# A change to a kernel

A Trainium2 kernel in Tile for eight cores. Each change is traced through the code before it is run; then its result is given, and at the end why.

## The reference

~~~python
import numpy as np
import jax
import jax.numpy as jnp
def _softmax(x, axis=-1):
    return jax.nn.softmax(x, axis=axis)
def _gelu(x):
    return jax.nn.gelu(x, approximate=True)
def _silu(x):
    return jax.nn.silu(x)
def _sigmoid(x):
    return jax.nn.sigmoid(x)
def _layernorm(x, axis=-1, eps=1e-05):
    m = jnp.mean(x, axis=axis, keepdims=True)
    v = jnp.var(x, axis=axis, keepdims=True)
    return (x - m) / jnp.sqrt(v + eps)
def _scatter_add(tgt, idx, src, axis=0):
    return tgt.at[idx].add(src)
def _segment_sum(src, seg, n):
    return jax.ops.segment_sum(src, seg, n)
kernel_name = 'mk_macaron_d1_jaxref_r8_000ea0'
def setup_float32(seed: int=0):
    np.random.seed(seed)
    _w = jnp.asarray
    def _L0_attn_setup():
        import jax, jax.numpy as jnp
        import numpy as np
        N_HEADS = 16
        def _rope_tables(seq_len, head_dim, dtype=jnp.float32):
            pos = jnp.arange(seq_len, dtype=jnp.float32)[:, None]
            exps = -jnp.arange(0, head_dim, 2, dtype=jnp.float32) / head_dim
            thetas = jnp.repeat(jnp.power(10000.0, exps), 2)
            angles = pos * thetas[None, :]
            return (jnp.cos(angles).astype(dtype), jnp.sin(angles).astype(dtype))
        def _apply_rope(x, cos, sin):
            x_even = x[..., 0::2]
            x_odd = x[..., 1::2]
            x_rot = jnp.stack((-x_odd, x_even), axis=-1).reshape(x.shape)
            return x * cos[None, :, None, :] + x_rot * sin[None, :, None, :]
        key = jax.random.key(0)
        ks = jax.random.split(key, 5)
        B, S, E = (2, 256, 256)
        scale = 1.0 / np.sqrt(E)
        return {'x': jax.random.normal(ks[0], (B, S, E), dtype=jnp.float32), 'Wq': jax.random.normal(ks[1], (E, E), dtype=jnp.float32) * scale, 'bq': jnp.zeros((E,), dtype=jnp.float32), 'Wk': jax.random.normal(ks[2], (E, E), dtype=jnp.float32) * scale, 'bk': jnp.zeros((E,), dtype=jnp.float32), 'Wv': jax.random.normal(ks[3], (E, E), dtype=jnp.float32) * scale, 'bv': jnp.zeros((E,), dtype=jnp.float32), 'Wo': jax.random.normal(ks[4], (E, E), dtype=jnp.float32) * scale, 'bo': jnp.zeros((E,), dtype=jnp.float32)}
    _L0_attn_in = _L0_attn_setup()
    def _L0_ffn_setup():
        import jax, jax.numpy as jnp
        import numpy as np
        B, S, D, H = (4, 256, 256, 1024)
        def fwht(x):
            orig_shape = x.shape
            n = orig_shape[-1]
            x = x.reshape(-1, n)
            h = 1
            while h < n:
                xb = x.reshape(-1, n // (2 * h), 2, h)
                a = xb[:, :, 0, :]
                b = xb[:, :, 1, :]
                x = jnp.stack([a + b, a - b], axis=2).reshape(-1, n)
                h *= 2
            scale = jnp.asarray(1.0 / np.sqrt(n), dtype=x.dtype)
            return (x * scale).reshape(orig_shape)
        key = jax.random.key(0)
        kx, k1, k2, k3 = jax.random.split(key, 4)
        x = jax.random.normal(kx, (B, S, D), dtype=jnp.float32)
        W1 = jax.random.normal(k1, (H, D), dtype=jnp.float32) * (1.0 / np.sqrt(D))
        W2 = jax.random.normal(k2, (D, H), dtype=jnp.float32) * (1.0 / np.sqrt(H))
        W3 = jax.random.normal(k3, (H, D), dtype=jnp.float32) * (1.0 / np.sqrt(D))
        return {'x': x, 'W1': W1, 'W2': W2, 'W3': W3}
    _L0_ffn_in = _L0_ffn_setup()
    _d = {'L0_attn_x': _L0_attn_in['x'], 'L0_attn_Wq': _L0_attn_in['Wq'], 'L0_attn_bq': _L0_attn_in['bq'], 'L0_attn_Wk': _L0_attn_in['Wk'], 'L0_attn_bk': _L0_attn_in['bk'], 'L0_attn_Wv': _L0_attn_in['Wv'], 'L0_attn_bv': _L0_attn_in['bv'], 'L0_attn_Wo': _L0_attn_in['Wo'], 'L0_attn_bo': _L0_attn_in['bo'], 'L0_ffn_W1': _L0_ffn_in['W1'], 'L0_ffn_W2': _L0_ffn_in['W2'], 'L0_ffn_W3': _L0_ffn_in['W3']}
    _x0 = _d['L0_attn_x']
    _d['L0_attn_x'] = jax.random.normal(jax.random.fold_in(jax.random.key(0), 1), (4, 1024, 256), dtype=_x0.dtype)
    del _x0
    return _d
def reference_float32(L0_attn_x, L0_attn_Wq, L0_attn_bq, L0_attn_Wk, L0_attn_bk, L0_attn_Wv, L0_attn_bv, L0_attn_Wo, L0_attn_bo, L0_ffn_W1, L0_ffn_W2, L0_ffn_W3):
    def _L0_attn_ref(x, Wq, bq, Wk, bk, Wv, bv, Wo, bo):
        import jax, jax.numpy as jnp
        import numpy as np
        N_HEADS = 16
        def _rope_tables(seq_len, head_dim, dtype=jnp.float32):
            pos = jnp.arange(seq_len, dtype=jnp.float32)[:, None]
            exps = -jnp.arange(0, head_dim, 2, dtype=jnp.float32) / head_dim
            thetas = jnp.repeat(jnp.power(10000.0, exps), 2)
            angles = pos * thetas[None, :]
            return (jnp.cos(angles).astype(dtype), jnp.sin(angles).astype(dtype))
        def _apply_rope(x, cos, sin):
            x_even = x[..., 0::2]
            x_odd = x[..., 1::2]
            x_rot = jnp.stack((-x_odd, x_even), axis=-1).reshape(x.shape)
            return x * cos[None, :, None, :] + x_rot * sin[None, :, None, :]
        B, S, E = x.shape
        H = N_HEADS
        D = E // H
        cos, sin = _rope_tables(S, D, x.dtype)
        q = (x @ Wq + bq).reshape(B, S, H, D)
        k = (x @ Wk + bk).reshape(B, S, H, D)
        v = (x @ Wv + bv).reshape(B, S, H, D)
        q = _apply_rope(q, cos, sin)
        k = _apply_rope(k, cos, sin)
        scores = jnp.einsum('bshd,bthd->bhst', q, k) / jnp.sqrt(jnp.asarray(D, x.dtype))
        causal = jnp.triu(jnp.ones((S, S), dtype=bool), k=1)
        scores = jnp.where(causal[None, None], -jnp.inf, scores)
        attn = jax.nn.softmax(scores, axis=-1)
        out = jnp.einsum('bhst,bthd->bshd', attn, v).reshape(B, S, E)
        return out @ Wo + bo
    def _L0_ffn_ref(x, W1, W2, W3):
        import jax, jax.numpy as jnp
        import numpy as np
        B, S, D, H = (4, 256, 256, 1024)
        def fwht(x):
            orig_shape = x.shape
            n = orig_shape[-1]
            x = x.reshape(-1, n)
            h = 1
            while h < n:
                xb = x.reshape(-1, n // (2 * h), 2, h)
                a = xb[:, :, 0, :]
                b = xb[:, :, 1, :]
                x = jnp.stack([a + b, a - b], axis=2).reshape(-1, n)
                h *= 2
            scale = jnp.asarray(1.0 / np.sqrt(n), dtype=x.dtype)
            return (x * scale).reshape(orig_shape)
        up_gate = jnp.einsum('bsd,hd->bsh', x, W1)
        up_lin = jnp.einsum('bsd,hd->bsh', x, W3)
        hidden = jax.nn.silu(up_gate) * up_lin
        hidden = fwht(hidden)
        out = jnp.einsum('bsh,dh->bsd', hidden, W2)
        return out
    x = L0_attn_x
    x = x + 0.5 * _L0_ffn_ref(_layernorm(x, axis=-1), L0_ffn_W1, L0_ffn_W2, L0_ffn_W3)
    x = x + _L0_attn_ref(_layernorm(x, axis=-1), L0_attn_Wq, L0_attn_bq, L0_attn_Wk, L0_attn_bk, L0_attn_Wv, L0_attn_bv, L0_attn_Wo, L0_attn_bo)
    x = x + 0.5 * _L0_ffn_ref(_layernorm(x, axis=-1), L0_ffn_W1, L0_ffn_W2, L0_ffn_W3)
    return x
_drawn_inputs = setup_float32
def setup_float32(seed=0):
    import zlib
    import numpy as np
    out = dict(_drawn_inputs(seed))
    spreads = {'L0_attn_bq': (0.0, 0.799),
     'L0_attn_bk': (0.0, 0.8),
     'L0_attn_bv': (0.0, 0.1),
     'L0_attn_bo': (0.0, 0.1)}
    factors = {}
    for name, (base, spread) in spreads.items():
        noise = np.random.default_rng([zlib.crc32(name.encode()), seed]).standard_normal(out[name].shape)
        drawn = base * np.exp(spread * noise) if base else spread * noise
        out[name] = jnp.asarray(drawn.astype(out[name].dtype))
    for name, factor in factors.items():
        out[name] = (out[name] * factor).astype(out[name].dtype)
    return out
def setup_inputs():
    return {k: jnp.asarray(v).astype(jnp.bfloat16) for k, v in setup_float32(0).items()}
def reference(**inputs):
    out = reference_float32(**{k: v.astype(jnp.float32) for k, v in inputs.items()})
    return jax.tree.map(lambda v: v.astype(jnp.bfloat16), out)
~~~

## The kernel

This version passes the check below.

~~~python
import contextlib
import ml_dtypes
import numpy as np
import concourse.bass as bass
import concourse.tile as tile
from concourse import mybir
from concourse.libnrt import PhysicalAddress
from concourse.replica_groups import get_dma_mask_from_physical, logical_to_physical_core_id
BF = mybir.dt.bfloat16
F32 = mybir.dt.float32
I32 = mybir.dt.int32
AF = mybir.ActivationFunctionType
OP = mybir.AluOpType
AX = mybir.AxisListType
POOL = mybir.EngineType.Pool
SP = mybir.EngineType.SP
PE = mybir.EngineType.PE
ACT = mybir.EngineType.Activation
NU = 4
BOUND = 240.0
PLAN = ["F2 F2", "F2 Q1 Q1 Q1", "F2 F2", "F3 F2 F3", "F3 F3 Q0 Q2", "Q2 Q2 F3", "F3 B0", "B0 B0", "B0 B0 Q1", "Q3 Q3",
        "Q3 B0", "B0 B1", "B1 B1 Q2", "B1 B1", "B1 Q3", "B1", "B2", "B2 B2", "B2 B2", "B2"]
def input_shard_spec():
    return {
        "L0_attn_x": (("core_a", "core_b"), None, None),
        "L0_attn_Wq": (None, "hbm"),
        "L0_attn_Wk": (None, "hbm"),
        "L0_attn_Wv": (None, "hbm"),
        "L0_ffn_W2": (("core_a", "core_b", "hbm"), None),
        "L0_attn_bq": ("hbm",),
        "L0_attn_bk": ("hbm",),
    }
def _split(mask, n):
    bits = [e for e in range(16) if mask >> e & 1]
    k = len(bits) // n
    return [sum(1 << e for e in bits[i * k:(i + 1) * k]) for i in range(n)]
class Route:
    def __init__(self, arm):
        self.rank = arm.logical % 8
        base = arm.logical - self.rank
        self.ph = [logical_to_physical_core_id(base + r, arm.node_id_4, trn_type="TRN2") for r in range(8)]
    def dst(self, r):
        pa = PhysicalAddress.from_phys(self.ph[r])
        return dict(rid=pa.rid, pnc=pa.pnc)
    def mask(self, r):
        return get_dma_mask_from_physical(self.ph[self.rank], self.ph[r])
    def pairs(self):
        free, got = 0xFFFF, {}
        for to in sorted(range(8), key=lambda t: (bin(self.mask(t)).count("1"), t)):
            m = _split(self.mask(to) & free, bin(self.mask(to) & free).count("1") // 2)[0]
            free &= ~m
            got[to] = m
        return got
def _consts():
    ident = np.eye(128, dtype=np.float32)
    r = np.arange(128)
    strip = (r[:, None] // 32) == (r[None, :] // 32)
    same = (r[:, None] % 16) == (r[None, :] % 16)
    dup = (strip & same).astype(np.float32)
    d0 = dup * ((r % 32) < 16)[None, :]
    had = np.array([[1.0]])
    while had.shape[0] < 128:
        had = np.block([[had, had], [had, -had]])
    had = had / 128.0
    cmask = np.where(r[None, :] <= r[:, None], 0.0, -1e30)
    sones = np.zeros((128, 4))
    sones[r, r // 32] = 1.0
    db = (strip & (r[:, None] % 32 == 16)).astype(np.float32)
    small = np.concatenate([ident, dup, had, d0, cmask, db, sones], axis=1)
    pos = np.arange(1024, dtype=np.float32)[None, :]
    ex = (-np.arange(0, 16, 2, dtype=np.float32) / 16.0).astype(np.float32)
    th = np.repeat(np.power(np.float32(10000.0), ex), 2).astype(np.float32)
    ang = pos * th[:, None]
    cs = np.concatenate([np.cos(ang), np.sin(ang)], axis=0)
    cs = np.tile(cs, (4, 1))
    cols = np.zeros((128, 2), np.float32)
    cols[:, 0] = (r % 32) < 16
    cols[:, 1] = (r % 32) == 16
    return small.astype(ml_dtypes.bfloat16), cs.astype(ml_dtypes.bfloat16), cols
def kernel(tc, ins, outs):
    nc = tc.nc
    V, S, P, T = nc.vector, nc.scalar, nc.gpsimd, nc.tensor
    out = outs[0]
    pre = "L0_attn_"
    small_np, cs_np, cols_np = _consts()
    small_d = nc.inline_tensor(small_np, name="k_small")
    cs_d = nc.inline_tensor(cs_np, name="k_cs")
    cols_d = nc.inline_tensor(cols_np, name="k_cols")
    with contextlib.ExitStack() as ctx:
        sb = ctx.enter_context(tc.tile_pool(name="sb", bufs=1))
        wk = ctx.enter_context(tc.tile_pool(name="wk", bufs=3))
        pS = ctx.enter_context(tc.tile_pool(name="pS", bufs=5, space=bass.MemoryType.PSUM))
        pA = ctx.enter_context(tc.tile_pool(name="pA", bufs=1, space=bass.MemoryType.PSUM))
        pM = ctx.enter_context(tc.tile_pool(name="pM", bufs=2, space=bass.MemoryType.PSUM))
        def sbt(shape, dt, name):
            return sb.tile(shape, dt, name=name)
        def bank(shape, dt, name, wide):
            return (pS if wide else pM).tile(shape, dt, name=name, tag="s" if wide else "m")
        small = sbt([128, 772], BF, "small")
        ident, dup, had, d0m, cmask, db = (small[:, 128 * i:128 * i + 128] for i in range(6))
        sones = small[:, 768:772]
        xs = sbt([128, NU, 256], BF, "xs")
        w1n = sbt([128, 8, 256], BF, "w1n")
        w3n = sbt([128, 8, 256], BF, "w3n")
        w2n = sbt([32, 1024], BF, "w2n")
        wqn = sbt([128, 2, 128], BF, "wqn")
        wkn = sbt([128, 2, 128], BF, "wkn")
        wvn = sbt([128, 2, 128], BF, "wvn")
        won = sbt([128, 2, 256], BF, "won")
        wos = sbt([128, 2, 2, 256], BF, "wos")
        bqn = sbt([1, 2, 128], BF, "bqn")
        bvn = sbt([128, 2], BF, "bvn")
        bon = sbt([1, 256], BF, "bon")
        cs = sbt([128, 1024], BF, "cs")
        cols = sbt([128, 2], F32, "cols")
        P.memset(wos[:], 0.0)
        h = nc.sync.partition_id() % 2
        xb = ins[pre + "x"][0].rearrange("(u h p) d -> h p u d", u=NU, h=2, p=128)
        nc.scalar.dma_start(out=small[:], in_=small_d[:, :])
        nc.sync.dma_start(out=xs[:], in_=xb[bass.ds(h, 1)].rearrange("h p u d -> (h p) u d"))
        w1v = ins["L0_ffn_W1"].rearrange("(a p) d -> p a d", p=128)
        w3v = ins["L0_ffn_W3"].rearrange("(a p) d -> p a d", p=128)
        nc.scalar.dma_start(out=w1n[:, 0:4], in_=w1v[:, 0:4])
        nc.sync.dma_start(out=w3n[:, 0:4], in_=w3v[:, 0:4])
        nc.scalar.dma_start(out=w2n[:], in_=ins["L0_ffn_W2"][:, :])
        nc.sync.dma_start(out=w1n[:, 4:8], in_=w1v[:, 4:8])
        nc.sync.dma_start(out=w3n[:, 4:8], in_=w3v[:, 4:8])
        for t, n in ((wqn, "Wq"), (wkn, "Wk"), (wvn, "Wv")):
            nc.sync.dma_start(out=t[:], in_=ins[pre + n].rearrange("(k p) e -> p k e", p=128))
        nc.sync.dma_start(out=bqn[:, 0], in_=ins[pre + "bq"].rearrange("(o c) -> o c", o=1))
        nc.sync.dma_start(out=bqn[:, 1], in_=ins[pre + "bk"].rearrange("(o c) -> o c", o=1))
        nc.sync.dma_start(out=cs[:], in_=cs_d[:, :])
        nc.sync.dma_start(out=won[:], in_=ins[pre + "Wo"].rearrange("(k p) e -> p k e", p=128))
        nc.sync.dma_start(out=bon[:], in_=ins[pre + "bo"].rearrange("(o c) -> o c", o=1))
        nc.sync.dma_start(out=bvn[:], in_=ins[pre + "bv"].rearrange("(k p) -> p k", p=128))
        wov = ins[pre + "Wo"].rearrange("(s j e) d -> j e s d", s=4, j=4)
        for j in range(4):
            nc.sync.dma_start(out=wos[32 * j:32 * j + 16].rearrange("e a g d -> e (a g) d"), in_=wov[j])
        nc.sync.dma_start(out=cols[:], in_=cols_d[:, :])
        ones = sbt([128, 128], BF, "ones")
        P.memset(ones[:], 1.0)
        onesf = sbt([128, 1], F32, "onesf")
        P.memset(onesf[:], 1.0)
        zeros = sbt([128, 512], BF, "zeros")
        P.memset(zeros[:], 0.0)
        mhalf = sbt([128, NU], F32, "mhalf")
        P.memset(mhalf[:], -0.5)
        Vt = sbt([128, 2 * NU, 8, 32], BF, "Vt")
        P.memset(Vt[:], 0.0)
        P.memset(Vt[:, :, :, 16], 1.0)
        cv = sbt([128, 256], BF, "cv")
        P.memset(cv[:], 0.0)
        nrm = sbt([128, NU], F32, "nrm")
        P.memset(nrm[:], 0.0)
        mneg = sbt([128, 2, 2, 4, 32], BF, "mneg")
        P.memset(mneg[:], 0.0)
        xt2 = [sbt([128, 2, 2, 128], BF, f"xt2_{u}") for u in range(NU)]
        aT = [[sbt([128, 2, 2, 128], BF, f"aT{w}_{u}") for u in range(NU)] for w in range(2)]
        gat = [[sbt([128, 8, 256], BF, f"gat{w}_{u}") for u in range(NU)] for w in range(2)]
        w2T = sbt([128, 8, 8, 32], BF, "w2T")
        fall = sbt([1, 8], F32, "fall")
        SX, SA, SG, SW, SF, SA2, SG2 = 0, NU, 2 * NU, 3 * NU, 3 * NU + 1, 3 * NU + 2, 3 * NU + 3
        cc = ctx.enter_context(tc.collective(
            replica_groups=[list(range(8))], sems=3 * NU + 4,
            shared_outs=[t[:] for t in xt2 + aT[0] + aT[1] + gat[0] + gat[1]] + [w2T[:], fall[:]]))
        def swap_halves(src_of, dst_of, sem, acq):
            for arm in tc.SwitchCoreId([POOL]):
                r = Route(arm)
                me, pr = r.rank % 2, r.rank ^ 1
                m = _split(r.mask(pr), 2)
                cc.remote_dma_fused([
                    bass.RemoteDMATransfer(
                        dma_engine_mask=m[i], srcs=[src_of(to % 2)],
                        dsts=[bass.Dst(dst_of(me), write_sem=cc.sems[sem].sem, **r.dst(to))])
                    for i, to in enumerate((pr, r.rank))])
            if acq is not None:
                cc.wait_inc(cc.sems[sem], 16, acquire=[acq], expected_ns=1500)
        def gather_all(src, dst_of, sem, acq):
            for arm in tc.SwitchCoreId([POOL]):
                r = Route(arm)
                cc.remote_dma_fused([
                    bass.RemoteDMATransfer(
                        dma_engine_mask=m, srcs=[src],
                        dsts=[bass.Dst(dst_of(r.rank), write_sem=cc.sems[sem].sem, **r.dst(to))])
                    for to, m in r.pairs().items()])
            cc.wait_inc(cc.sems[sem], 16, acquire=[acq], expected_ns=2500)
        def norm_stats(src, n, name):
            st = wk.tile([128, n, 6], F32, name=name + "st", tag="st")
            mv = wk.tile([128, n, 2], F32, name=name + "mv", tag="mv")
            rs = wk.tile([128, n], F32, name=name + "rs", tag="rs")
            for i in range(n):
                V.bn_stats(out=st[:, i], in_=src(i))
                V.bn_aggr(out=mv[:, i], in_=st[:, i])
            ve = wk.tile([128, n], F32, name=name + "ve", tag="ve")
            V.tensor_scalar(out=ve[:], in0=mv[:, :, 1], scalar1=1e-5, scalar2=None, op0=OP.add)
            P.tensor_tensor(out=rs[:], in0=ve[:], in1=mhalf[:, 0:n], op=OP.pow)
            return mv, rs
        def normalize(dst, src, mv, rs, i):
            V.tensor_scalar(out=dst, in0=src, scalar1=mv[:, i, 0:1], scalar2=rs[:, i:i + 1],
                            op0=OP.subtract, op1=OP.mult)
        def transpose2(dst, src, wide):
            tp = bank([128, 2, 128], BF, "tp", wide)
            for k in range(2):
                T.transpose(out=tp[:, k], in_=src[:, k * 128:(k + 1) * 128], identity=ident)
            V.tensor_copy(out=dst, in_=tp[:])
        w1T = sbt([128, 2, 1024], BF, "w1T")
        w3T = sbt([128, 2, 1024], BF, "w3T")
        x1T = [sbt([128, 2, 128], BF, f"x1T_{u}") for u in range(NU)]
        wqs = sbt([128, 2, 8, 32], BF, "wqs")
        wks = sbt([128, 2, 8, 32], BF, "wks")
        bs = sbt([1, 2, 8, 32], BF, "bs")
        bcol = sbt([128, 4], F32, "bcol")
        x1 = sbt([128, NU, 256], F32, "x1")
        x2 = sbt([128, NU, 256], F32, "x2")
        def prep_ln():
            mv1, rs1 = norm_stats(lambda i: xs[:, i], NU, "n1")
            for u in range(NU):
                xh = wk.tile([128, 256], BF, name="xh", tag="xh")
                normalize(xh[:], xs[:, u], mv1, rs1, u)
                transpose2(x1T[u][:], xh[:], True)
        def prep_w13(i):
            for wn, wT in ((w1n, w1T), (w3n, w3T)):
                for k in range(2):
                    tp = bank([128, 512], BF, "wtp", True)
                    for a in range(4):
                        T.transpose(out=tp[:, a * 128:(a + 1) * 128], in_=wn[:, 4 * i + a, k * 128:(k + 1) * 128], identity=ident)
                    (S.copy if k else V.tensor_copy)(out=wT[:, k, i * 512:(i + 1) * 512], in_=tp[:])
        def prep_w2():
            tp = bank([128, 8, 32], BF, "wtp2", True)
            for a in range(8):
                T.transpose(out=tp[:, a], in_=w2n[:, a * 128:(a + 1) * 128], identity=ident[0:32, 0:32])
            cur = sbt([128, 8, 32], BF, "w2b")
            V.tensor_copy(out=cur[:], in_=tp[:])
            for st in range(3):
                nxt = sbt([128, 8, 32], BF, f"w2b{st}")
                a = cur[:].rearrange("p (m two s) d -> p m two (s d)", two=2, s=1 << st)
                b = nxt[:].rearrange("p (m two s) d -> p m two (s d)", two=2, s=1 << st)
                V.tensor_tensor(out=b[:, :, 0], in0=a[:, :, 0], in1=a[:, :, 1], op=OP.add)
                V.tensor_tensor(out=b[:, :, 1], in0=a[:, :, 0], in1=a[:, :, 1], op=OP.subtract)
                cur = nxt
            tp = bank([128, 8, 32], F32, "wtp3", True)
            T.matmul(out=tp[:], lhsT=had, rhs=cur[:], start=True, stop=True)
            w2o = sbt([128, 8, 32], BF, "w2o")
            V.tensor_copy(out=w2o[:], in_=tp[:])
            gather_all(w2o[:], lambda r: w2T[:, r], SW, w2T[:])
        def prep_qk():
            for dst, src in ((wqs, wqn), (wks, wkn), (bs, bqn)):
                d = dst[:].rearrange("p k h e -> p (k h) e")
                s = src[:].rearrange("p k (h e) -> p (k h) e", e=16)
                P.tensor_copy(out=d[:, :, 0:16], in_=s)
                P.tensor_scalar(out=d[:, :, 16:32:2], in0=s[:, :, 1:16:2], scalar1=-1.0, scalar2=None, op0=OP.mult)
                P.tensor_copy(out=d[:, :, 17:32:2], in_=s[:, :, 0:16:2])
        def prep_bias():
            bp = bank([128, 512], F32, "bp", True)
            bsf = bs[:].rearrange("p k (g j) e -> p (k g) (j e)", g=2)
            for i in range(4):
                T.matmul(out=bp[:, i:i + 1], lhsT=bsf[:, i], rhs=ones[0:1, 0:1], start=True, stop=True)
            V.tensor_copy(out=bcol[:], in_=bp[:, 0:4])
            cp = bank([1, 256], F32, "cp", True)
            for k in range(2):
                T.matmul(out=cp[:], lhsT=bvn[:, k:k + 1], rhs=won[:, k], start=k == 0, stop=k == 1)
            V.tensor_tensor(out=cv[0:1, :], in0=cp[:], in1=bon[:], op=OP.add)
        def ffn(xT, early, wide):
            hd = wk.tile([128, 8, 128], BF, name="hd", tag="hd")
            for i in range(4):
                gu = bank([128, 2, 256], F32, "gu", wide)
                for b, w in ((0, w1T), (1, w3T)):
                    for a in range(2):
                        hb = 2 * i + a
                        for k in range(2):
                            T.matmul(out=gu[:, b, a * 128:(a + 1) * 128], lhsT=w[:, k, hb * 128:(hb + 1) * 128], rhs=xT[:, k],
                                     start=k == 0, stop=k == 1)
                hs = hd[:, 2 * i:2 * i + 2].rearrange("p a t -> p (a t)")
                th = wk.tile([128, 256], BF, name="th", tag="th")
                if early:
                    S.activation(out=th[:], in_=gu[:, 0], func=AF.Silu)
                    V.scalar_tensor_tensor(out=hs, in0=th[:], scalar=2.0, in1=gu[:, 1], op0=OP.mult, op1=OP.mult)
                else:
                    S.activation(out=th[:], in_=gu[:, 0], func=AF.Tanh, scale=0.5)
                    ga = wk.tile([128, 256], BF, name="ga", tag="ga")
                    V.scalar_tensor_tensor(out=ga[:], in0=th[:], scalar=1.0, in1=gu[:, 0], op0=OP.add, op1=OP.mult)
                    V.tensor_tensor(out=hs, in0=ga[:], in1=gu[:, 1], op=OP.mult)
                yield
            yp = bank([128, 8, 32], F32, "yp", wide)
            for hb in range(8):
                T.matmul(out=yp[:], lhsT=hd[:, hb], rhs=w2T[:, :, hb], start=hb == 0, stop=hb == 7)
            return yp[:].rearrange("p r d -> p (r d)")
        QS = [sbt([128, 2, 256], BF, f"QS_{u}") for u in range(NU)]
        KD = sbt([128, 2, 1024], BF, "KD")
        def front(u, early, wide):
            yp = yield from ffn(x1T[u], early, wide)
            V.tensor_tensor(out=x1[:, u], in0=xs[:, u], in1=yp, op=OP.add)
            mv, rs = norm_stats(lambda i: x1[:, u], 1, f"n2_{u}")
            xh = wk.tile([128, 256], BF, name="xh", tag="xh")
            normalize(xh[:], x1[:, u], mv, rs, 0)
            yield
            t = sbt([128, 2, 128], BF, f"x2T_{u}")
            transpose2(t[:], xh[:], wide)
            swap_halves(lambda to: t[:], lambda me: xt2[u][:, me], SX + u, xt2[u][:])
            yield
        def qkv(u, wide):
            ks = wk.tile([128, 2, 256], BF, name="ks", tag="ks")
            ct = cs[:, u * 256:(u + 1) * 256]
            for w, o, dst in ((wqs, 0, QS[u]), (wks, 2, ks)):
                qp = bank([128, 2, 256], F32, "qp", wide)
                wv = w[:].rearrange("p k (g j) e -> p k g (j e)", g=2)
                for g in range(2):
                    for k in range(2):
                        T.matmul(out=qp[:, g].rearrange("p (a t) -> p a t", a=2), lhsT=wv[:, k, g], rhs=xt2[u][:, :, k],
                                 start=k == 0, stop=k == 1)
                for g in range(2):
                    V.scalar_tensor_tensor(out=dst[:, g], in0=qp[:, g], scalar=bcol[:, o + g:o + g + 1], in1=ct, op0=OP.add, op1=OP.mult)
                yield
            vp = bank([128, 2, 128], F32, "vp", wide)
            for a in range(2):
                for k in range(2):
                    T.matmul(out=vp[:, a], lhsT=xt2[u][:, a, k], rhs=wvn[:, k], start=k == 0, stop=k == 1)
            V.tensor_copy(out=Vt[:, 2 * u:2 * u + 2, :, 0:16].rearrange("p a h e -> p (a h) e"),
                          in_=vp[:].rearrange("p a (h e) -> p (a h) e", e=16))
            kd = bank([128, 2, 256], F32, "kd", wide)
            T.matmul(out=kd[:], lhsT=dup, rhs=ks[:], start=True, stop=True)
            S.copy(out=KD[:, :, u * 256:(u + 1) * 256], in_=kd[:])
            sq = wk.tile([128, 2, 2, 256], BF, name="sq", tag="sq")
            kv = KD[:, :, u * 256:(u + 1) * 256]
            P.tensor_tensor(out=sq[:, 0], in0=QS[u][:], in1=QS[u][:], op=OP.mult)
            P.tensor_tensor(out=sq[:, 1], in0=kv, in1=kv, op=OP.mult)
            yield
            n2 = bank([128, 2, 4, 4], F32, "n2", wide)
            for i in range(2):
                for j in range(4):
                    T.matmul(out=n2[:, i, j], lhsT=sq[:, i, j // 2, (j % 2) * 128:(j % 2) * 128 + 128], rhs=sones,
                             start=True, stop=True)
            ov = wk.tile([128, 2, 16], F32, name="ov", tag="ov")
            for i in range(2):
                V.tensor_scalar(out=ov[:, i], in0=n2[:, i].rearrange("p a b -> p (a b)"), scalar1=BOUND * (1 + i), scalar2=None,
                                op0=OP.is_gt)
            V.tensor_reduce(out=nrm[:, u:u + 1], in_=ov[:].rearrange("p a b -> p (a b)"), op=OP.add, axis=AX.X)
            yield
        def share_flag():
            fl = bank([1, NU], F32, "fl", False)
            T.matmul(out=fl[:], lhsT=onesf[:], rhs=nrm[:], start=True, stop=True)
            mine = sbt([1, 1], F32, "mine")
            V.tensor_reduce(out=mine[:], in_=fl[:], op=OP.add, axis=AX.X)
            gather_all(mine[:], lambda r: fall[:, r:r + 1], SF, fall[:])
            flag = sbt([1, 1], I32, "flag")
            with nc.allow_low_precision("a count that is exact in int32"):
                V.tensor_reduce(out=flag[:], in_=fall[:], op=OP.add, axis=AX.X)
            return flag
        def true_max(u):
            mx = wk.tile([128, 2, 2, 4], F32, name="mx", tag="mx")
            for qb in range(2):
                n = 256 * u + 128 * (qb + 1)
                for g in range(2):
                    for j in range(4):
                        r = slice(32 * j, 32 * j + 32)
                        mk = wk.tile([128, 2], F32, name="mk", tag="mk")
                        for k0 in range(0, n, 512):
                            k1 = min(n, k0 + 512)
                            last = k1 == n
                            sp = pS.tile([128, 512], F32, name="sm", tag="s")
                            T.matmul(out=sp[:, 0:k1 - k0], lhsT=QS[u][r, g, qb * 128:qb * 128 + 128], rhs=KD[r, g, k0:k1],
                                     start=True, stop=not last)
                            if last:
                                T.matmul(out=sp[:, k1 - k0 - 128:k1 - k0], lhsT=ident, rhs=cmask, start=False, stop=True)
                            V.tensor_reduce(out=mk[:, k0 // 512:k0 // 512 + 1], in_=sp[:, 0:k1 - k0], op=OP.max, axis=AX.X)
                        V.tensor_reduce(out=mx[:, qb, g, j:j + 1], in_=mk[:, 0:(n + 511) // 512], op=OP.max, axis=AX.X)
            V.tensor_scalar(out=mneg[:].rearrange("p a g j e -> p (a g j) e")[:, :, 16],
                            in0=mx[:].rearrange("p a g j -> p (a g j)"), scalar1=-1.0, scalar2=None, op0=OP.mult)
            qn = bank([128, 2, 256], F32, "qn", False)
            T.matmul(out=qn[:], lhsT=d0m, rhs=QS[u][:], start=True, stop=False)
            for g in range(2):
                for qb in range(2):
                    T.matmul(out=qn[:, g, qb * 128:qb * 128 + 128], lhsT=mneg[:, qb, g].rearrange("p j e -> p (j e)"), rhs=ident,
                             start=False, stop=g == 1 and qb == 1)
            V.tensor_copy(out=QS[u][:], in_=qn[:])
        class Attend:
            def __init__(self, u):
                self.u = u
                self.todo = [(c, g) for c in [u] + list(range(u)) for g in range(2)]
                self.n = len(self.todo)
            def zero(self):
                self.av = pA.tile([128, 2, 256], F32, name="av", tag="a")
                T.matmul(out=self.av[:], lhsT=zeros[:, 0:128], rhs=zeros[:], start=True, stop=False, skip_group_check=True)
            def scores(self, i):
                c, g = self.todo[i]
                diag = c == self.u
                self.w = 384 if diag else 512
                self.sp = [pS.tile([128, 512], F32, name="sp", tag="s") for _ in range(4)]
                self.pr = wk.tile([128, 4, 512], BF, name="pr", tag="pr")
                for b in range(2):
                    q0 = 128 if (diag and b) else 0
                    kb = 2 * c + b
                    for j in range(4):
                        r = slice(32 * j, 32 * j + 32)
                        T.matmul(out=self.sp[j][:, b * 256:b * 256 + 256 - q0], lhsT=KD[r, g, kb * 128:(kb + 1) * 128],
                                 rhs=QS[self.u][r, g, q0:256], start=True, stop=True)
                return (i, self.pr)
            def exps(self, js):
                for j in js:
                    S.activation(out=self.pr[:, j, 0:self.w], in_=self.sp[j][:, 0:self.w], func=AF.Exp, scale=0.25)
            def mask(self, i):
                if self.todo[i][0] == self.u:
                    dv = self.pr[:].rearrange("p j (b q) -> p j b q", b=2)[:, :, :, 0:128]
                    P.affine_select(out=dv, in_=dv, pattern=[[0, 4], [0, 2], [1, 128]], compare_op=OP.is_ge,
                                    fill=0.0, base=0, channel_multiplier=-1)
            def values(self, job):
                i, pr = job
                c, g = self.todo[i]
                for b in range(2):
                    q0 = 128 if (c == self.u and b) else 0
                    for j in range(4):
                        T.matmul(out=self.av[32 * j:32 * j + 32, g, q0:256], lhsT=Vt[:, 2 * c + b, 4 * g + j],
                                 rhs=pr[:, j, b * 256:b * 256 + 256 - q0], start=False, stop=False, skip_group_check=True)
            def drain(self):
                self.avs = wk.tile([128, 2, 256], BF, name="avs", tag="avs")
                S.copy(out=self.avs[:], in_=self.av[:])
            def finish(self, way, send=True):
                u = self.u
                dn = bank([128, 2, 256], F32, "dn", False)
                T.matmul(out=dn[:], lhsT=db, rhs=self.avs[:], start=True, stop=True)
                rc = wk.tile([128, 2, 256], F32, name="rc", tag="rc")
                V.reciprocal(out=rc[:], in_=dn[:])
                at = sbt([128, 2, 2, 128], BF, f"at{way}_{u}")
                V.tensor_tensor(out=at[:].rearrange("p a g t -> p g a t"),
                                in0=self.avs[:].rearrange("p g (a t) -> p g a t", a=2),
                                in1=rc[:].rearrange("p g (a t) -> p g a t", a=2), op=OP.mult)
                self.at = at
                if send:
                    swap_halves(lambda to: at[:, to], lambda me: aT[way][u][:, me], SA + u, aT[way][u][:])
        def back(u, way, wide):
            op = bank([128, 256], F32, "op", wide)
            for a in range(2):
                for g in range(2):
                    T.matmul(out=op[:], lhsT=aT[way][u][:, a, g], rhs=wos[:, a, g], start=a + g == 0, stop=False)
            T.matmul(out=op[:], lhsT=ones[:], rhs=cv[:], start=False, stop=True)
            V.tensor_tensor(out=x2[:, u], in0=x1[:, u], in1=op[:], op=OP.add)
            mv, rs = norm_stats(lambda i: x2[:, u], 1, f"n3_{u}")
            xh = wk.tile([128, 256], BF, name="xh", tag="xh")
            normalize(xh[:], x2[:, u], mv, rs, 0)
            yield
            t = wk.tile([128, 2, 128], BF, name="x3T", tag="x3T")
            transpose2(t[:], xh[:], wide)
            yield
            yp = yield from ffn(t, False, wide)
            ot = sbt([128, 256], BF, f"ot{way}_{u}")
            V.tensor_tensor(out=ot[:], in0=x2[:, u], in1=yp, op=OP.add)
            ov = out.rearrange("b (u h p) d -> u h p b d", u=NU, h=2, p=128)
            g = gat[way][u]
            for arm in tc.SwitchCoreId([POOL, SP]):
                r = Route(arm)
                sem = cc.sems[SG2 if way else SG + u]
                cc.remote_dma_fused([bass.RemoteDMATransfer(
                    dma_engine_mask=r.mask(0), srcs=[ot[:]],
                    dsts=[bass.Dst(g[:, r.rank], write_sem=sem.sem, **r.dst(0))])])
                if r.rank == 0:
                    done = [u] if way == 0 else range(NU) if u == NU - 1 else []
                    if done:
                        cc.wait_inc(sem, 96 * len(done), acquire=[gat[way][i][:] for i in done])
                    for i in done:
                        for hh in range(2):
                            nc.sync.dma_start(out=ov[i, hh], in_=gat[way][i][:].rearrange("p (b h) d -> p h b d", h=2)[:, hh])
            yield
        def run(gen):
            for _ in gen:
                pass
        order = tc.manual_schedule(engines={PE, ACT})
        with order:
            prep_ln()
            prep_w13(0)
            prep_qk()
            prep_w2()
            prep_w13(1)
            st = {}
            for u in range(NU):
                st[f"F{u}"] = front(u, u < 2, u < 2)
                st[f"Q{u}"] = qkv(u, u < 1)
                st[f"B{u}"] = back(u, 0, u == 3)
            def step(plan):
                for name in plan.split():
                    next(st[name])
            step("F0 F0 F0 F0 F1 F0 F1 F1 F0")
            prep_bias()
            step("F1 F1 Q0 Q0 Q0 F1")
            plan = PLAN
            units = [Attend(u) for u in range(NU)]
            jobs = [(a, i) for a in units for i in range(a.n)]
            prev = None
            for k in range(len(jobs) + 1):
                if prev is not None and prev[1][0] == 0:
                    prev[0].zero()
                if k < len(jobs):
                    a, i = jobs[k]
                    job = (a, a.scores(i))
                    a.exps([0, 1])
                else:
                    job = None
                if prev is not None:
                    pa, pj = prev
                    pa.values(pj)
                    ended = pj[0] == pa.n - 1
                    if ended:
                        pa.drain()
                if k < len(jobs):
                    a.exps([2, 3])
                    a.mask(i)
                if prev is not None and ended:
                    pa.finish(0)
                prev = job
                if k < len(plan):
                    step(plan[k])
            flag = share_flag()
            run(st["B2"])
            run(st["B3"])
        bad = nc.values_load(flag[0:1, 0:1], min_val=0, max_val=1 << 24)
        with tc.If(bad > 0):
            for u in range(NU):
                true_max(u)
            V.tensor_scalar(out=KD[:], in0=KD[:], scalar1=cols[:, 0:1], scalar2=cols[:, 1:2], op0=OP.mult, op1=OP.add)
            again = [Attend(u) for u in range(NU)]
            for a in again:
                a.zero()
                for i in range(a.n):
                    job = a.scores(i)
                    a.exps(range(4))
                    a.mask(i)
                    a.values(job)
                a.drain()
                a.finish(1, send=False)
            for a in again:
                swap_halves(lambda to: a.at[:, to], lambda me: aT[1][a.u][:, me], SA2, None)
            cc.wait_inc(cc.sems[SA2], 16 * NU, acquire=[t[:] for t in aT[1]], expected_ns=1500)
            for u in range(NU):
                run(back(u, 1, False))
~~~

## The check

Each version is built for the chip and then run in the instruction-level simulator with its race detector on. The run must end, and the outputs must be finite and agree with the reference within bounds. A version can fail by a data race, a semaphore race, a deadlock, NaN or inf, wrong values, a read of memory that it has not written, or a refusal by the build. The simulator fills memory that was never written with NaN and refuses most reads of bytes that still belong to an earlier tile. Tile gives a tile its slot at its first write; tiles of one tag take their slots in the order in which the code first writes them, while other ready work may be reordered; a deadlock over slots is found when the kernel is built.

## Change 1, to the kernel above

~~~diff
--- before.py
+++ after.py
@@ -18,8 +18,10 @@
 ACT = mybir.EngineType.Activation
 NU = 4
 BOUND = 240.0
-PLAN = ["F2 F2", "F2 Q1 Q1 Q1", "F2 F2", "F3 F2 F3", "F3 F3 Q0 Q2", "Q2 Q2 F3", "F3 B0", "B0 B0", "B0 B0 Q1", "Q3 Q3",
-        "Q3 B0", "B0 B1", "B1 B1 Q2", "B1 B1", "B1 Q3", "B1", "B2", "B2 B2", "B2 B2", "B2"]
+PLAN = ["F2 Q1", "Q1 Q1 F2", "F3 A0 F3 A0", "F3 F3 Q0", "F3 Q2", "Q2 Q2 F3",
+        "B0 A1 Q1 A1", "B0 Q3", "B0 Q3", "B0 Q3", "B0 B0", "B0 B1",
+        "B1 A2 Q2 A2", "B1 B1", "B1 B1 Q3", "B1", "B2 C", "B2", "B2 B2", "B2 B2",
+        "A3 B2 A3"]
 def input_shard_spec():
     return {
         "L0_attn_x": (("core_a", "core_b"), None, None),
@@ -89,16 +91,16 @@
     with contextlib.ExitStack() as ctx:
         sb = ctx.enter_context(tc.tile_pool(name="sb", bufs=1))
         wk = ctx.enter_context(tc.tile_pool(name="wk", bufs=3))
-        pS = ctx.enter_context(tc.tile_pool(name="pS", bufs=5, space=bass.MemoryType.PSUM))
+        pS = ctx.enter_context(tc.tile_pool(name="pS", bufs=4, space=bass.MemoryType.PSUM))
         pA = ctx.enter_context(tc.tile_pool(name="pA", bufs=1, space=bass.MemoryType.PSUM))
-        pM = ctx.enter_context(tc.tile_pool(name="pM", bufs=2, space=bass.MemoryType.PSUM))
+        pM = ctx.enter_context(tc.tile_pool(name="pM", bufs=3, space=bass.MemoryType.PSUM))
         def sbt(shape, dt, name):
             return sb.tile(shape, dt, name=name)
         def bank(shape, dt, name, wide):
             return (pS if wide else pM).tile(shape, dt, name=name, tag="s" if wide else "m")
         small = sbt([128, 772], BF, "small")
         ident, dup, had, d0m, cmask, db = (small[:, 128 * i:128 * i + 128] for i in range(6))
-        sones = small[:, 768:772]
+        sones, dsel = small[:, 768:772], small[:, 640:768:32]
         xs = sbt([128, NU, 256], BF, "xs")
         w1n = sbt([128, 8, 256], BF, "w1n")
         w3n = sbt([128, 8, 256], BF, "w3n")
@@ -113,16 +115,18 @@
         bon = sbt([1, 256], BF, "bon")
         cs = sbt([128, 1024], BF, "cs")
         cols = sbt([128, 2], F32, "cols")
-        P.memset(wos[:], 0.0)
+        warm = sbt([1, 8], F32, "warm")
+        V.memset(warm[:], 0.0)
         h = nc.sync.partition_id() % 2
         xb = ins[pre + "x"][0].rearrange("(u h p) d -> h p u d", u=NU, h=2, p=128)
-        nc.scalar.dma_start(out=small[:], in_=small_d[:, :])
-        nc.sync.dma_start(out=xs[:], in_=xb[bass.ds(h, 1)].rearrange("h p u d -> (h p) u d"))
         w1v = ins["L0_ffn_W1"].rearrange("(a p) d -> p a d", p=128)
         w3v = ins["L0_ffn_W3"].rearrange("(a p) d -> p a d", p=128)
+        nc.sync.dma_start(out=xs[:], in_=xb[bass.ds(h, 1)].rearrange("h p u d -> (h p) u d"))
+        nc.scalar.dma_start(out=small[:, 0:128], in_=small_d[:, 0:128])
         nc.scalar.dma_start(out=w1n[:, 0:4], in_=w1v[:, 0:4])
         nc.sync.dma_start(out=w3n[:, 0:4], in_=w3v[:, 0:4])
         nc.scalar.dma_start(out=w2n[:], in_=ins["L0_ffn_W2"][:, :])
+        nc.sync.dma_start(out=small[:, 128:772], in_=small_d[:, 128:772])
         nc.sync.dma_start(out=w1n[:, 4:8], in_=w1v[:, 4:8])
         nc.sync.dma_start(out=w3n[:, 4:8], in_=w3v[:, 4:8])
         for t, n in ((wqn, "Wq"), (wkn, "Wk"), (wvn, "Wv")):
@@ -137,6 +141,7 @@
         for j in range(4):
             nc.sync.dma_start(out=wos[32 * j:32 * j + 16].rearrange("e a g d -> e (a g) d"), in_=wov[j])
         nc.sync.dma_start(out=cols[:], in_=cols_d[:, :])
+        P.memset(wos[:], 0.0)
         ones = sbt([128, 128], BF, "ones")
         P.memset(ones[:], 1.0)
         onesf = sbt([128, 1], F32, "onesf")
@@ -159,6 +164,7 @@
         gat = [[sbt([128, 8, 256], BF, f"gat{w}_{u}") for u in range(NU)] for w in range(2)]
         w2T = sbt([128, 8, 8, 32], BF, "w2T")
         fall = sbt([1, 8], F32, "fall")
+        flag = sbt([1, 1], I32, "flag")
         SX, SA, SG, SW, SF, SA2, SG2 = 0, NU, 2 * NU, 3 * NU, 3 * NU + 1, 3 * NU + 2, 3 * NU + 3
         cc = ctx.enter_context(tc.collective(
             replica_groups=[list(range(8))], sems=3 * NU + 4,
@@ -212,12 +218,13 @@
         bcol = sbt([128, 4], F32, "bcol")
         x1 = sbt([128, NU, 256], F32, "x1")
         x2 = sbt([128, NU, 256], F32, "x2")
-        def prep_ln():
-            mv1, rs1 = norm_stats(lambda i: xs[:, i], NU, "n1")
-            for u in range(NU):
-                xh = wk.tile([128, 256], BF, name="xh", tag="xh")
-                normalize(xh[:], xs[:, u], mv1, rs1, u)
-                transpose2(x1T[u][:], xh[:], True)
+        def prep_ln(u):
+            mv1, rs1 = norm_stats(lambda i: xs[:, u], 1, f"n1_{u}")
+            xh = wk.tile([128, 256], BF, name="xh", tag="xh")
+            normalize(xh[:], xs[:, u], mv1, rs1, 0)
+            yield
+            transpose2(x1T[u][:], xh[:], True)
+            yield
         def prep_w13(i):
             for wn, wT in ((w1n, w1T), (w3n, w3T)):
                 for k in range(2):
@@ -238,11 +245,13 @@
                 V.tensor_tensor(out=b[:, :, 0], in0=a[:, :, 0], in1=a[:, :, 1], op=OP.add)
                 V.tensor_tensor(out=b[:, :, 1], in0=a[:, :, 0], in1=a[:, :, 1], op=OP.subtract)
                 cur = nxt
+            yield
             tp = bank([128, 8, 32], F32, "wtp3", True)
             T.matmul(out=tp[:], lhsT=had, rhs=cur[:], start=True, stop=True)
             w2o = sbt([128, 8, 32], BF, "w2o")
             V.tensor_copy(out=w2o[:], in_=tp[:])
             gather_all(w2o[:], lambda r: w2T[:, r], SW, w2T[:])
+            yield
         def prep_qk():
             for dst, src in ((wqs, wqn), (wks, wkn), (bs, bqn)):
                 d = dst[:].rearrange("p k h e -> p (k h) e")
@@ -342,10 +351,9 @@
             mine = sbt([1, 1], F32, "mine")
             V.tensor_reduce(out=mine[:], in_=fl[:], op=OP.add, axis=AX.X)
             gather_all(mine[:], lambda r: fall[:, r:r + 1], SF, fall[:])
-            flag = sbt([1, 1], I32, "flag")
             with nc.allow_low_precision("a count that is exact in int32"):
                 V.tensor_reduce(out=flag[:], in_=fall[:], op=OP.add, axis=AX.X)
-            return flag
+            yield
         def true_max(u):
             mx = wk.tile([128, 2, 2, 4], F32, name="mx", tag="mx")
             for qb in range(2):
@@ -411,22 +419,33 @@
                     for j in range(4):
                         T.matmul(out=self.av[32 * j:32 * j + 32, g, q0:256], lhsT=Vt[:, 2 * c + b, 4 * g + j],
                                  rhs=pr[:, j, b * 256:b * 256 + 256 - q0], start=False, stop=False, skip_group_check=True)
-            def drain(self):
-                self.avs = wk.tile([128, 2, 256], BF, name="avs", tag="avs")
-                S.copy(out=self.avs[:], in_=self.av[:])
             def finish(self, way, send=True):
                 u = self.u
-                dn = bank([128, 2, 256], F32, "dn", False)
-                T.matmul(out=dn[:], lhsT=db, rhs=self.avs[:], start=True, stop=True)
-                rc = wk.tile([128, 2, 256], F32, name="rc", tag="rc")
-                V.reciprocal(out=rc[:], in_=dn[:])
+                avs = wk.tile([128, 2, 256], BF, name="avs", tag="avs")
+                V.tensor_copy(out=avs[:], in_=self.av[:])
+                yield
+                dn = bank([128, 2, 2, 4], F32, "dn", False)
+                for a in range(2):
+                    for g in range(2):
+                        T.matmul(out=dn[:, a, g], lhsT=avs[:, g, a * 128:(a + 1) * 128], rhs=dsel, start=True, stop=True)
+                rc = wk.tile([128, 16], F32, name="rc", tag="rc")
+                V.reciprocal(out=rc[:], in_=dn[:].rearrange("p a g j -> p (a g j)"))
+                rx = wk.tile([128, 2, 2, 128], BF, name="rx", tag="rx")
+                V.tensor_copy(out=rx[:].rearrange("p a g (j e) -> p (a g j) e", e=32),
+                              in_=rc[:].unsqueeze(2).to_broadcast([128, 16, 32]))
+                yield
+                rb = bank([128, 2, 2, 128], F32, "rb", False)
+                for a in range(2):
+                    for g in range(2):
+                        T.matmul(out=rb[:, a, g], lhsT=rx[:, a, g], rhs=ident,
+                                 start=True, stop=True)
                 at = sbt([128, 2, 2, 128], BF, f"at{way}_{u}")
-                V.tensor_tensor(out=at[:].rearrange("p a g t -> p g a t"),
-                                in0=self.avs[:].rearrange("p g (a t) -> p g a t", a=2),
-                                in1=rc[:].rearrange("p g (a t) -> p g a t", a=2), op=OP.mult)
+                V.tensor_tensor(out=at[:].rearrange("p a g t -> p g a t"), in0=avs[:].rearrange("p g (a t) -> p g a t", a=2),
+                                in1=rb[:].rearrange("p a g t -> p g a t"), op=OP.mult)
                 self.at = at
                 if send:
                     swap_halves(lambda to: at[:, to], lambda me: aT[way][u][:, me], SA + u, aT[way][u][:])
+                yield
         def back(u, way, wide):
             op = bank([128, 256], F32, "op", wide)
             for a in range(2):
@@ -465,50 +484,50 @@
                 pass
         order = tc.manual_schedule(engines={PE, ACT})
         with order:
-            prep_ln()
-            prep_w13(0)
-            prep_qk()
-            prep_w2()
-            prep_w13(1)
+            S.activation(out=warm[:, 0:1], in_=warm[:, 1:2], func=AF.Silu)
             st = {}
             for u in range(NU):
-                st[f"F{u}"] = front(u, u < 2, u < 2)
+                st[f"N{u}"] = prep_ln(u)
+                st[f"F{u}"] = front(u, u < 3, u < 3)
                 st[f"Q{u}"] = qkv(u, u < 1)
                 st[f"B{u}"] = back(u, 0, u == 3)
+            st["W"] = prep_w2()
+            st["C"] = share_flag()
             def step(plan):
                 for name in plan.split():
                     next(st[name])
-            step("F0 F0 F0 F0 F1 F0 F1 F1 F0")
+            step("N0")
+            prep_w13(0)
+            step("W N0 F0 F0 W")
+            prep_w13(1)
+            step("N1 F0 F0 N1 F1 F1")
+            prep_qk()
+            step("F0 N2 F1 F1 N2 F0")
             prep_bias()
-            step("F1 F1 Q0 Q0 Q0 F1")
-            plan = PLAN
+            step("F1 F2 F2 Q0 Q0 F2 F2 N3 Q0 F1 N3")
+            S.activation(out=warm[:, 2:3], in_=warm[:, 1:2], func=AF.Exp)
             units = [Attend(u) for u in range(NU)]
+            for a in units:
+                st[f"A{a.u}"] = a.finish(0)
             jobs = [(a, i) for a in units for i in range(a.n)]
             prev = None
             for k in range(len(jobs) + 1):
                 if prev is not None and prev[1][0] == 0:
                     prev[0].zero()
+                job = None
                 if k < len(jobs):
                     a, i = jobs[k]
                     job = (a, a.scores(i))
-                    a.exps([0, 1])
-                else:
-                    job = None
                 if prev is not None:
                     pa, pj = prev
                     pa.values(pj)
-                    ended = pj[0] == pa.n - 1
-                    if ended:
-                        pa.drain()
+                    if pj[0] == pa.n - 1:
+                        step(f"A{pa.u}")
                 if k < len(jobs):
-                    a.exps([2, 3])
+                    a.exps(range(4))
                     a.mask(i)
-                if prev is not None and ended:
-                    pa.finish(0)
                 prev = job
-                if k < len(plan):
-                    step(plan[k])
-            flag = share_flag()
+                step(PLAN[k])
             run(st["B2"])
             run(st["B3"])
         bad = nc.values_load(flag[0:1, 0:1], min_val=0, max_val=1 << 24)
@@ -524,8 +543,7 @@
                     a.exps(range(4))
                     a.mask(i)
                     a.values(job)
-                a.drain()
-                a.finish(1, send=False)
+                run(a.finish(1, send=False))
             for a in again:
                 swap_halves(lambda to: a.at[:, to], lambda me: aT[1][a.u][:, me], SA2, None)
             cc.wait_inc(cc.sems[SA2], 16 * NU, acquire=[t[:] for t in aT[1]], expected_ns=1500)
~~~

### Trace

1. Diff inventory.
- `PLAN`: 21 new entries, with `A*` and `C` names.
- `pS` goes 5 to 4 banks and `pM` 2 to 3.
- `dsel` is a strided view of `small`.
- `P.memset(wos[:], 0.0)` moves from before the loads to after the `cols` load.
- `warm` is new; `small` loads in two pieces.
- `flag` is allocated early.
- `prep_ln`, `prep_w2`, `share_flag` and `finish` become generators.
- `drain` goes; `finish` gets `dn` [128,2,2,4], `rx`, `rb`.
- The driver order changes; `exps(range(4))` now follows `values`.

2. Plan arithmetic. Units give 2+4+6+8 = 20 jobs, so k runs 0..20 and `step(PLAN[k])` needs 21 entries: 6+6+8+1 = 21. Does any `next` run past its generator's end?
- `front` yields 6 times. F0 and F1 take 6 before the loop. F2 takes 4, then k=0 and k=1. F3 takes k=2 (two), k=3 (two), k=4, k=5.
- `qkv` yields 4 times. Q0 is 3 + k=3; Q1 is k=0, two at k=1, k=6; Q2 is k=4, two at k=5, k=12; Q3 is k=7, 8, 9, 14.
- `back` yields 7 times. B0 ends at k=11, B1 at k=15, B2 at k=20; the later `run(st["B2"])` simply exhausts it.
- `finish` yields 3 times: one at the unit's last `values` (k=2, 6, 12, 20) and two in `PLAN[k]`.
- W takes 2 and C takes 1.
No StopIteration arises.

3. Producers before consumers. Scores of u=0 at k=0 need KD block 0, from Q0's third step, before the loop. u=1 starts at k=2, with Q1's third step at k=1. u=2 starts at k=6, Q2 at k=5. u=3 starts at k=12, Q3 at k=9. B0 at k=6 follows A0 at k=2; B1 at k=11 follows A1 at k=6; B2 at k=16 follows A2 at k=12. C at k=16 needs all four `nrm` columns, the last from Q3 at k=14. F0's first two steps use `hb` 0..3, which `prep_w13(0)` covers; `prep_w13(1)` precedes its third; the second W precedes the fifth. `prep_qk` precedes `prep_bias`, which precedes Q0. Both N steps precede each F. All in order.

4. The moved memset. Which value does `wos` hold when `back` reads it? The lines now run:
`for j in range(4): nc.sync.dma_start(out=wos[32 * j:32 * j + 16]..., in_=wov[j])`
`nc.sync.dma_start(out=cols[:], in_=cols_d[:, :])`
`P.memset(wos[:], 0.0)`
The loads write partitions 0–15, 32–47, 64–79 and 96–111. The memset then covers all 128 partitions. The two overlap, so Tile tracks a write-after-write dependency and makes the memset wait for the loads; there is no race, but the later write wins. Formerly the memset came first and only the pad rows 16–31 of each strip stayed zero. Does anything rewrite `wos` afterwards? Its remaining use is `rhs=wos[:, a, g]` in `back`. No line writes it again. So `wos` is zero in full.

5. Consequence. In `back`, four matmuls `aT[way][u][:, a, g]` by `wos[:, a, g]` add zero, and the fifth adds `cv`, which is bv@Wo + bo taken from `won`, a different tile. Thus `x2 = x1 + cv`: the attention product is missing from every row. For early tokens softmax averages one or few values, and v has entries of order 1, so the missing term (attn out @ Wo, with Wo scaled by 1/16) is of order 1 there, shrinking as more keys are averaged. Row 0 alone loses its whole v@Wo. Every number stays finite: x1 and cv are finite, and layer norm has eps 1e-5.

6. Could something stop the run earlier? PSUM: 4+1+3 = 8 banks of 2 KiB, which is the full count. `rb` [128,2,2,128] F32 is 2 KiB, one bank; `dn` is 64 bytes.

7. Slot deadlock with `pS` at 4. `scores` takes all four slots. At k, they wait for `exps` of k-1, which sit earlier in the manual ACT order and depend on scores k-1. F2's wide `yp` at k=0 takes a slot after exps of job 0 and is released by the V reads in that step; scores at k=1 then also wait on V. The order on PE is zero, scores, values, plan, so no later PE instruction is needed to free a slot. `pM` tiles are read inside their own step. `av`: `tensor_copy` to `avs` is emitted at k=2 and the next `zero` at k=3. No cycle.

8. `wk` rotation at 3. `hd` has at most F0, F1, F2 open; F0's is consumed before F3 starts. `sq` has at most two open. `xh` has F0's and N2's open together. Within three.

9. New operands. `dsel = small[:, 640:768:32]` picks columns 0, 32, 64, 96 of `db`; column 32s holds a 1 at row 32s+16, so `dn[t,a,g,j]` is the denominator of strip j. It sits inside `small[:, 128:772]`, loaded before use. `rx` repeats the reciprocal 32 times per strip; `rb = rx.T @ ident` gives it at partition (j e), column t. The multiply has one PSUM input (`rb`) and one SBUF input, inside the PSUM page's limit of one tensor input from PSUM for VectorE. Each matmul into `dn` and `rb` is a single start/stop group, and clearing the bank's written bits leaves earlier columns' data, as the Trainium skill's PSUM page states. In `avs`, row 16 of each strip holds the denominator, the other pad rows are zero, and all are multiplied finitely.

10. `warm` is set by `V.memset(warm[:], 0.0)` before both activations read column 1. `flag` is written in C before `values_load`. `mask` and `exps` keep their order. Nothing closes earlier than the output comparison.

11. The fallback branch reads the same `wos`, so it could not restore the value even if taken.

12. Weighing. The one certain fault is step 4: on every schedule the memset follows the loads and erases Wo. The build and the run should finish with finite outputs, and the comparison should then miss the attention term. The remaining doubt is how loose the bounds are, since late rows lose only a small term. The forecast is wrong values.

Verdict before the run: it gives wrong values (chance of passing: 4 in 100).

### Result

The version gave wrong values.

~~~text
AssertionError: relative error 1.595819e-01 > 2e-2
assert 0.15958189181520263 < 0.02
~~~

## Trying a fix

Step 4 found this fault: the memset moved behind the loads zeroes `wos`. The relative error of 1.595819e-01 against 2e-2 fits step 5's missing attention product. The pad rows still need zeros, so the memset must precede the four `wos` loads.

~~~diff
--- before.py
+++ after.py
@@ -138,9 +138,9 @@
         nc.sync.dma_start(out=bon[:], in_=ins[pre + "bo"].rearrange("(o c) -> o c", o=1))
         nc.sync.dma_start(out=bvn[:], in_=ins[pre + "bv"].rearrange("(k p) -> p k", p=128))
+        P.memset(wos[:], 0.0)
         wov = ins[pre + "Wo"].rearrange("(s j e) d -> j e s d", s=4, j=4)
         for j in range(4):
             nc.sync.dma_start(out=wos[32 * j:32 * j + 16].rearrange("e a g d -> e (a g) d"), in_=wov[j])
         nc.sync.dma_start(out=cols[:], in_=cols_d[:, :])
-        P.memset(wos[:], 0.0)
         ones = sbt([128, 128], BF, "ones")
         P.memset(ones[:], 1.0)
~~~

The memset now comes first in program order, so each load waits for it, rows 0 to 15 of every strip keep Wo, and the pad rows stay zero. No tile or semaphore is added, and the order of the Pool instructions in the code is unchanged. The remaining risk is a value error in the new `dn`, `rx`, `rb` chain that the zeroed `wos` hid; its indices agree on paper, and the bf16 rounding of `rx` is far below 2e-2. Chance of passing: 93 in 100.

The patched version passed the check.

The pass confirms the cause: putting the memset ahead of the four loads, with nothing else altered, brings the error under 2e-2. The values of the `dn`, `rx`, `rb` chain pass with it. The patch cures the fault and leaves the rest of the change in place. It gives up one freedom: the four loads wait for the Pool memset again. No second such place shows. The patched version was not run on a chip.

## Why change 1 failed

Where two writes overlap in one tile, Tile keeps the order in which the code writes them. The rule comes from its write-after-write tracking. The move changed that order and left no race to report. Before the change the memset stood ahead of all the loads, which then overwrote their own rows and left zeros in the pad rows.

A chip would be harmed too, since the generated semaphores enforce the same order there; not run.

The trace in hindsight. The forecast was right. Step 4 decided it, by asking which of two overlapping writes to `wos` comes last; step 5 followed the zeros to `x2`.

The result settles step 12's doubt about loose bounds: the error is about 8 times the limit. The patched version's pass settles the simulator side of steps 2, 3, 7 and 9, whose plan, pools and operands it shares.

To carry over. When a change moves a whole-tile memset past loads that fill part of the same tile, check which write comes last in the code: Tile keeps that order, so a later memset gives clean zeros with no race reported.
